# A change to a kernel

A Trainium2 kernel in raw Bass for eight cores. Each change is traced through the code before it is run; then its result is given, and at the end why.

## The inputs

The reference program's inputs, by name, type and shape, before any split over the cores:

~~~text
x: float32 [4, 512, 512]
ctx_1024: float32 [4, 512, 256]
g_xattn: float32 [2]
g_ffn: float32 [2]
L0_xattn_Wq: float32 [128, 256]
L0_xattn_bq: float32 [128]
L0_xattn_Wk: float32 [128, 256]
L0_xattn_bk: float32 [128]
L0_ffn_w_gate_up: float32 [4096, 512]
L0_ffn_w_down: float32 [512, 2048]
L1_xattn_Wq: float32 [512, 2048]
L1_xattn_Wk: float32 [256, 2048]
L1_xattn_Wv: float32 [256, 2048]
L1_xattn_Wo: float32 [2048, 512]
L1_xattn_gq: float32 [128]
L1_xattn_gk: float32 [128]
L1_ffn_gate_w: float32 [512, 8]
L1_ffn_w1: float32 [8, 512, 256]
L1_ffn_b1: float32 [8, 256]
L1_ffn_w2: float32 [8, 256, 512]
L1_ffn_b2: float32 [8, 512]
L1_ffn_shared_w1: float32 [512, 512]
L1_ffn_shared_b1: float32 [512]
L1_ffn_shared_w2: float32 [512, 512]
L1_ffn_shared_b2: float32 [512]
~~~

## The kernel

This version passes the check below. Parts that the changes do not touch are left out, as marked.

~~~python
from contextlib import ExitStack
import numpy as np
from concourse import mybir
F32 = mybir.dt.float32
F32R = mybir.dt.float32r
ALU = mybir.AluOpType
ACT = mybir.ActivationFunctionType
AX_X = mybir.AxisListType.X
CORES = 8
P = 128
B, S, D = 4, 512, 512
N = B * S // CORES
HALVES = S // N
T = N // P
SC = S // P
DC = D // P
CC = 256 // P
INTER = 2048
GCOLS = 256
IC = GCOLS // P
SWIGLU_GROUPS = INTER // GCOLS
H, HD = 16, 128
PAIRS = H // 2
QUADS = H // 4
E = 8
EXPERT_GROUPS = E + 2
EPS = 1e-5
B2_ROWS = 64 + E + 1
TILE = 1024
# ... lines 30 to 36 stand in the diff
    ("g", 2): [("K", 1, 0), ("K", 1, 1)], ("u", 2): [("K", 1, 2), ("K", 1, 3)],
    ("u", 3): [("KT", 1, 0), ("KT", 1, 1)], ("d", 2): [("KT", 1, 2), ("KT", 1, 3)],
    ("g", 4): [("K", 2, 0), ("K", 2, 1)], ("u", 4): [("K", 2, 2), ("K", 2, 3)],
    ("u", 5): [("KT", 2, 0), ("KT", 2, 1)], ("d", 4): [("KT", 2, 2), ("KT", 2, 3)],
    ("g", 6): [("K", 3, 0), ("K", 3, 1)], ("u", 6): [("K", 3, 2), ("K", 3, 3)],
    ("d", 6): [("KT", 3, j) for j in range(4)],
}
SWIGLU_ORDER = []
for _g in range(SWIGLU_GROUPS + 1):
    for _block in ([("g", _g), ("u", _g)] if _g < SWIGLU_GROUPS else []) + ([("d", _g - 1)] if _g else []):
        SWIGLU_ORDER += [_block] + SWIGLU_FILL.get(_block, [])
# ... lines 48 to 64 left out
GAP_FILL = [("V", 2, t) for t in range(4)] + [("V", 3, t) for t in range(4)]
# ... lines 66 to 68 left out
OUT_FIRST = {h: [(h - 1, t) for t in range(T)] for h in range(1, H)}
# ... lines 70 to 72 left out
OUT_ORDER = [x for h in range(1, H - 1) for x in OUT_FIRST[h]] + OUT_EARLY + OUT_FIRST[H - 1] + OUT_LAST
# ... lines 74 to 78 left out
ATTENTION_TILES = [("Wq", 1)] + [x for p in range(2, PAIRS) for x in (("Wq", p), ("Wo", p - 2))] + [
    ("Wo", PAIRS - 2), ("Wo", PAIRS - 1)]
EXPERT_TILES = [("w1", 0)] + [x for g in range(1, EXPERT_GROUPS) for x in (("w1", g), ("w2", g - 1))] + [
    ("w2", EXPERT_GROUPS - 1)]
LAST_PARTS = [(t, slice(0, D)) for t in range(T - 1)] + [(T - 1, slice(n * D // 2, (n + 1) * D // 2)) for n in range(2)]
# ... lines 84 to 101 left out
def expert_parts(g):
    return LAST_PARTS if g == EXPERT_GROUPS - 1 else [(t, slice(0, D)) for t in range(T)]
def f32(ap):
    return ap.bitcast(F32)
def build(nc, x_in, ctx_in, wa_in, wkv_in, wb_in, wc_in, wd_in, cols_in, gate_in, b2_in, out):
    ctx = ExitStack()
    with ctx:
        def sb(name, shape, dt=F32):
            return ctx.enter_context(nc.sbuf_tensor(name, shape, dt))
        def sem(name):
            return ctx.enter_context(nc.semaphore(name))
        X = sb("X", [P, T, D])
        XN = sb("XN", [P, T, D])
        P32 = XN
        RAW = sb("RAW", [P, RAW_SLOTS, TILE])
        SQ = sb("SQ", [P, 4 * (HD + 1)])
        SQ_K = SQ[:, :].rearrange("p (h d) -> p h d", h=4)
        IDENT = sb("IDENT", [P, P])
        COLS = sb("COLS", [P, NCOL])
        GATE_RAW = sb("GATE_RAW", [P, DC, E])
        with nc.sbuf_tensor("LAST_ROWS", [P, 2, CC, P], F32R) as LAST_ROWS:
            pass
        B2_RAW = sb("B2_RAW", [B2_ROWS, D])
        TRI = sb("TRI", [P, E, E])
# ... lines 126 to 142 left out
        SQ_Q = sb("SQ_Q", [P, 2, HD + 1])
        RQ = sb("RQ", [P, 2, 2, T])
        XTh = sb("XTh", [P, DC, N], F32R)
        XTl = sb("XTl", [P, DC, N], F32R)
# ... lines 147 to 150 left out
        KT = sb("KT", [P, H * 2 * S], F32R)
# ... lines 152 to 155 left out
        PS = ctx.enter_context(nc.psum_tensor("PS", [P, 8, 512], F32))
# ... lines 157 to 164 left out
        warm = sem("warm")
        setup, cols_ld, tanh_done, gqk_done, ln_shift = (sem(n) for n in ("setup", "cols_ld", "tanh_done", "gqk_done", "ln_shift"))
        x_ld = [sem(f"x_ld{t}") for t in range(T)]
        raw_ld = [sem(f"raw_ld{k}") for k in range(RAW_SLOTS)]
        w_hi, w_lo = sem("w_hi"), [sem("w_lo_pool"), sem("w_lo_vector")]
        ctx_ld = [sem(f"ctx_ld{c}") for c in range(CC)]
        ctx_hi, ctx_lo, wa_hi, wa_lo = (sem(n) for n in ("ctx_hi", "ctx_lo", "wa_hi", "wa_lo"))
        ln_stat, ln_mv, ln_ve, ln_rstd, ln_xn, ln_tr, ln_hi, ln_lo = (
            sem("ln_" + n) for n in ("stat", "mv", "ve", "rstd", "xn", "tr", "hi", "lo"))
        kv_mm = sem("kv_mm")
        kv_free = {bank: sem(f"kv_free{bank}") for bank in (0, 1, 2, 3, 6, 7)}
        k_cp, k_pow, k_sum, k_eps, k_rms, k_norm, v_hi, kt_hi = (sem(n) for n in ("k_cp", "k_pow", "k_sum", "k_eps", "k_rms", "k_norm", "v_hi", "kt_hi"))
        a_qk_mm, a_qk_hi, a_qk_lo, a_e_mm, a_max, a_exp, a_rsum, a_nrm, a_t_mm, a_t_hi, a_t_lo, a_o_mm, a_acc = (
            sem("a_" + n) for n in ("qk_mm", "qk_hi", "qk_lo", "e_mm", "max", "exp", "rsum", "nrm", "t_mm", "t_hi", "t_lo",
                                    "o_mm", "acc"))
        g_mm, u_mm, silu, h32, h_hi, h_lo, d_mm, b_acc = (
            sem("b_" + n) for n in ("g_mm", "u_mm", "silu", "h32", "h_hi", "h_lo", "d_mm", "acc"))
        q_mm, q_cp, q_pow, q_sq, qt_mm, q_hi, q_lo, vq, rq, s_mm, c_max, c_nb, c_exp, c_rsum, c_nrm, c_t_mm, c_t_hi, c_t_lo = (
            sem("c_" + n) for n in ("q_mm", "q_cp", "q_pow", "q_sq", "qt_mm", "q_hi", "q_lo", "vq", "rq", "s_mm", "max", "nb", "exp", "rsum", "nrm",
                                    "t_mm", "t_hi", "t_lo"))
        pv_mm, o_hi, o_lo, wo_mm, c_acc = (sem("c_" + n) for n in ("pv_mm", "o_hi", "o_lo", "wo_mm", "acc"))
        last_rows = sem("last_rows")
        gate_ld, b2_zero, gate_hi, gate_lo, b2_hi, b2_lo, tri = (
# ... lines 188 to 193 stand in the diff
            kind, k = tile
            if kind in ("K", "V"):
                return wkv_in[k, "KV".index(kind)]
            if kind in ("g", "u", "d"):
                return wb_in[k, "gud".index(kind)]
            if kind in ("Wq", "Wo"):
                return wc_in[k, ("Wq", "Wo").index(kind)]
            return wd_in[k, ("w1", "w2").index(kind)]
        def tile_done(tile):
            kind, k = tile
            return {"K": (kv_mm, 0), "V": (kv_mm, 0), "g": (g_mm, k + 1), "u": (u_mm, k + 1), "d": (d_mm, T * (k + 1)),
                    "Wq": (q_mm, 2 * k + 2), "Wo": (wo_mm, max(wo_count(2 * k + j, t) for j in range(2) for t in range(T)) if kind == "Wo" else 0), "w1": (e1_mm, IC * (k + 1)),
# ... lines 206 to 209 left out
        def parts(tile):
            slot = TILE_AT[tile] % RING
            return W_hi[:, slot, :], W_lo[:, slot, :]
        def wait_tile(pe, tile):
            i = TILE_AT[tile]
            pe.wait_ge(w_lo[LO_ON_VECTOR[i]], lo_count(i))
        def tile_hi(act, i):
# ... lines 217 to 220 left out
            nc.scalar.activation(W_hi[:, i % RING, :], RAW[:, slot, :], ACT.Copy).then_inc(w_hi, 1)
# ... lines 222 to 225 left out
        def lo_after(eng, ops, tile):
            i = TILE_AT[tile] + RING
            if i < len(TILES) and LO_ON_VECTOR[i] == (ops is nc.vector):
                tile_lo(eng, ops, i)
        def tile_after(act, tile):
            i = TILE_AT[tile] + RING
            if i < len(TILES):
                tile_hi(act, i)
# ... lines 234 to 246 left out
        def ln_minus_mean(pool, k, t):
            pool.wait_ge(ln_rstd, T * k + t + 1)
            nc.gpsimd.tensor_scalar(SHIFT[:, t:t + 1], MV[:, t, 0:1], RSTD[:, t:t + 1], -1.0, ALU.mult,
                                    ALU.mult).then_inc(ln_shift, 1)
        def ln_scale_scalar(act, t, shifts):
            act.wait_ge(ln_shift, shifts)
            nc.scalar.activation(XN[:, t, :], X[:, t, :], ACT.Identity, bias=SHIFT[:, t:t + 1],
                                 scale=RSTD[:, t:t + 1]).then_inc(ln_xn, 1)
        def ln_scale(dve, k, t):
            dve.wait_ge(ln_rstd, T * k + t + 1)
            nc.vector.tensor_scalar(XN[:, t, :], X[:, t, :], MV[:, t, 0:1], RSTD[:, t:t + 1], ALU.subtract,
                                    ALU.mult).then_inc(ln_xn, 1)
        def ln_transpose(pe, k, t):
            pe.wait_ge(ln_xn, T * k + t + 1)
            for c in range(DC):
                last = nc.tensor.transpose(PS[:, LN_BANKS[k][t], c * P:(c + 1) * P], XN[:, t, c * P:(c + 1) * P], IDENT[:, :])
            last.then_inc(ln_tr, 1)
        def ln_tile(k, t):
            rows = slice(t * P, (t + 1) * P)
            return PS[:, LN_BANKS[k][t], :].rearrange("p (c n) -> p c n", c=DC), XTh[:, :, rows], XTl[:, :, rows]
        def ln_hi_part(act, k, t):
            bank, hi, _ = ln_tile(k, t)
            act.wait_ge(ln_tr, T * k + t + 1)
            nc.scalar.activation(hi, bank, ACT.Copy).then_inc(ln_hi, 1)
        def ln_lo_part(dve, k, t):
            bank, hi, lo = ln_tile(k, t)
            dve.wait_ge(ln_hi, T * k + t + 1)
            nc.vector.tensor_tensor(lo, bank, f32(hi), ALU.subtract).then_inc(ln_lo, 1)
        def kv_products(pe, task, which):
            kind, q, t = task
            wh, wl = parts((kind, q))
            rows = slice(t * P, (t + 1) * P)
            for k in which:
# ... lines 280 to 283 left out
                x, w = ((CTh, wh), (CTl, wh), (CTh, wl))[k]
                for c in range(CC):
                    stationary = LAST_ROWS[:, k % 2, c, :] if task == GAP_FILL[7] else x[:, c, rows]
                    last = nc.tensor.matmul(PS[:, KV_BANK[kv_at(task)], :], stationary, w[:, c * 512:(c + 1) * 512],
                                            start=c == 0 and k == 0, stop=c == CC - 1 and k == 2)
            return last
        def ln_scale_half(dve, n):
            part = slice(n * 2 * P, (n + 1) * 2 * P)
            dve.wait_ge(ln_rstd, T * 4)
            nc.vector.tensor_scalar(XN[:, 1, part], X[:, 1, part], MV[:, 1, 0:1], RSTD[:, 1:2], ALU.subtract,
                                    ALU.mult).then_inc(ln_xn, 1)
        def ln_transpose_half(pe, n):
            pe.wait_ge(ln_xn, T * 3 + 2 + n)
            for c in (2 * n, 2 * n + 1):
                last = nc.tensor.transpose(PS[:, HALF_BANKS[n], c * P:(c + 1) * P], XN[:, 1, c * P:(c + 1) * P], IDENT[:, :])
            last.then_inc(ln_tr, 1)
        def ln_half(n):
            cs, rows = slice(2 * n, 2 * n + 2), slice(P, 2 * P)
            bank = PS[:, HALF_BANKS[n], :].rearrange("p (c n) -> p c n", c=DC)
            return bank[:, cs], XTh[:, cs, rows], XTl[:, cs, rows]
        def ln_hi_half(act, n):
            bank, hi, _ = ln_half(n)
            act.wait_ge(ln_tr, T * 3 + 2 + n)
            nc.scalar.activation(hi, bank, ACT.Copy).then_inc(ln_hi, 1)
        def ln_lo_half(dve, n):
            bank, hi, lo = ln_half(n)
            dve.wait_ge(ln_hi, T * 3 + 2 + n)
            nc.vector.tensor_tensor(lo, bank, f32(hi), ALU.subtract).then_inc(ln_lo, 1)
        def kv_tensor(pe, task):
# ... lines 313 to 319 left out
            if task in (("V", 1, 2), ("V", 1, 3)):
                pe.wait_ge(ln_lo, t - 1)
            if kv_done(n) > 1:
                pe.wait_ge(kv_free[bank], kv_done(n) - 1)
            if kind == "KT":
                for c in range(SC):
                    pe.wait_ge(k_norm, SC * q + c + 1)
                    last = nc.tensor.transpose(PS[:, bank, c * P:(c + 1) * P], K32[:, c, t * HD:(t + 1) * HD], IDENT[:, :])
# ... lines 328 to 331 left out
        def kv_scalar(act, task):
# ... lines 333 to 336 left out
            if kind == "K":
                nc.scalar.activation(K32[:, t, :], bank, ACT.Copy).then_inc(kv_free[KV_BANK[n]], 1)
            elif kind == "KT":
                nc.scalar.activation(keys(4 * q + t)[0], bank, ACT.Copy, scale=GQK[:, 0:1]).then_inc(kt_hi, 1)
            else:
                nc.scalar.activation(values(q)[0][:, t, :], bank, ACT.Copy).then_inc(v_hi, 1)
# ... lines 343 to 348 left out
        def kv_vector(dve, task):
# ... lines 350 to 359 left out
            elif kind == "KT":
                kh, kl = keys(4 * q + t)
                dve.wait_ge(kt_hi, kv_count("KT", task))
                nc.vector.scalar_tensor_tensor(kl, bank, GQK[:, 0:1], f32(kh), ALU.mult, ALU.subtract).then_inc(
# ... lines 364 to 368 left out
        def k_scale(pool, q, t):
# ... lines 370 to 374 left out
            nc.gpsimd.tensor_tensor(k, k, RK[:, t, :].unsqueeze(2).to_broadcast([P, 4, HD]), ALU.mult).then_inc(k_norm, 1)
# ... lines 376 to 383 left out
        Hh, Hl = (QH[:, k, :].rearrange("p (i n) -> p i n", i=IC) for k in range(2))
        Qh, Ql = (QH[:, k, :].rearrange("p (h n) -> p h n", h=2) for k in range(2))
        def head_parts(h):
            at = 2 * S * h
            return KT[:, at:at + N], KT[:, at + N:at + 2 * N]
        EH = [[KT[:, 2048 * s + 512 * k:2048 * s + 512 * (k + 1)].rearrange("p (i n) -> p i n", i=IC) for k in range(2)]
              for s in range(2)]
        GW = KT[:, 4096:4096 + DC * 2 * E].rearrange("p (c e) -> p c e", c=DC)
        GWh, GWl = GW[:, :, 0:E], GW[:, :, E:2 * E]
        B2, GT = KT[0:B2_ROWS, 5120:5632], KT[0:B2_ROWS, 6144:6144 + N]
        B2_LO, GT_LO = slice(32, 32 + E + 1), slice(64, 64 + E + 1)
        def expert_bank(g, n):
            return E2_BANK[g % 2] + n if n < T else E2_BANK[1 - g % 2]
        BIAS = [COLS[:, COL_BQ:COL_BQ + 1], COLS[:, COL_BK:COL_BK + 1]]
        QK_PARTS = [(0, slice(0, S), 2), (1, slice(0, S // 2), 3), (1, slice(S // 2, S), 0)]
        GATE_BANK, UP_BANK = [6, 4], [7, 5]
        Q_BANK, O_BANK, S_BANK, T_BANK = 2, 3, 4, 6
# ... lines 401 to 406 stand in the diff
        RANK = SQ[:, 16:32].rearrange("p (t e) -> p t e", t=T)
        GATES = SQ[:, 192:384].rearrange("p (t k e) -> p t k e", t=T, k=3)
        GS = SQ[:, 50:66].rearrange("p (t e) -> p t e", t=T)
        LGT = SQ[0:2 * E, 128:128 + N]
        LMAX, GSUM = SQ[:, 66:68], SQ[:, 68:70]
        CMP, CEQ = (SQ[:, 192 + 128 * k:320 + 128 * k].rearrange("p (t e j) -> p t e j", t=T, e=E) for k in range(2))
        def load_context(eng, c):
            eng.dma_start(RAW[:, 0, c * S:(c + 1) * S], ctx_in[:, c * S:(c + 1) * S]).then_inc(ctx_ld[c], 16)
        with nc.Block() as block:
            @block.sync
            def _(sp):
                sp.dma_start(RAW[:, 1, 0:512], wa_in).then_inc(raw_ld[1], 16)
                load_context(sp, 1)
                sp.dma_start(COLS[:, :], cols_in).then_inc(cols_ld, 16)
                for c in range(CC):
                    sp.wait_ge(ctx_ld[c], 16)
                for i, tile in enumerate(TILES):
# ... lines 424 to 434 left out
                    if tile == ("Wo", 2):
                        sp.wait_ge(b2_zero, 1)
                        for k in range(3):
                            sp.dma_start(B2_RAW[32 * k:32 * k + E + 1, :], b2_in).then_inc(gate_ld, 16)
# ... lines 439 to 443 left out
            def _(pool):
                nc.gpsimd.memset(IDENT[:, :], 0.0).then_inc(setup, 1)
                pool.wait_ge(setup, 1)
                nc.gpsimd.affine_select(out=IDENT[:, :], in_=IDENT[:, :], compare_op=ALU.not_equal, fill=1.0,
# ... lines 448 to 452 left out
                nc.gpsimd.memset(SQ_Q[:, :, HD:HD + 1], HD * EPS).then_inc(vq, 1)
                nc.gpsimd.memset(TRI[:, :, :], 1.0).then_inc(tri, 1)
                pool.wait_ge(tri, 1)
                nc.gpsimd.affine_select(out=TRI[:, :, :], in_=TRI[:, :, :], compare_op=ALU.is_gt, fill=0.0, base=0,
                                        pattern=[[1, E], [-1, E]], channel_multiplier=0).then_inc(tri, 1)
                def tile_after(tile):
                    lo_after(pool, nc.gpsimd, tile)
# ... lines 460 to 467 left out
                ln_minus_mean(pool, 0, 0)
                ln_rsqrt(pool, 0, 1)
                ln_minus_mean(pool, 0, 1)
# ... lines 471 to 474 left out
                pool.wait_ge(ln_xn, T * 2)
                tile_after(("V", 0))
                k_scale(pool, 0, 0)
                k_scale(pool, 0, 1)
                tile_after(("V", 1))
                for kind, *which in EVAC_ORDER:
                    if kind == "K":
                        k_scale(pool, *which)
                    elif kind == "split":
                        if which[0] == ("d", SWIGLU_GROUPS - 2):
# ... lines 485 to 487 left out
                                ln_rsqrt(pool, 2, t)
                            pool.wait_ge(ln_xn, T * 3)
                        tile_after(which[0])
                tile_after(("V", 2))
                query_rms(0)
                tile_after(("Wq", 0))
                pool.wait_ge(kv_mm, kv_at(GAP_FILL[7]) + 1)
                nc.gpsimd.memset(B2_RAW[:, :], 0.0).then_inc(b2_zero, 1)
                query_rms(1)
                tile_after(("V", 3))
# ... lines 498 to 507 stand in the diff
                for tile in EXPERT_TILES:
                    tile_after(tile)
            @block.scalar
            def _(act):
                load_context(act, 0)
                for c in range(CC):
                    act.wait_ge(ctx_ld[c], 16)
                    nc.scalar.activation(CTh[:, c, :], RAW[:, 0, c * S:(c + 1) * S], ACT.Copy).then_inc(ctx_hi, 1)
                act.wait_ge(cols_ld, 16)
                nc.scalar.activation(TG[:, :], COLS[:, 0:4], ACT.Tanh).then_inc(tanh_done, 1)
# ... lines 518 to 525 left out
                def attention_hi(c):
                    act.wait_ge(a_t_mm, c + 1)
                    nc.scalar.activation(APTh[:, c, :], PS[:, 4 + c, :], ACT.Copy).then_inc(a_t_hi, 1)
                attention_exp(0)
                attention_exp(1)
                ln_scale_scalar(act, 0, 1)
# ... lines 532 to 542 left out
                ln_scale_scalar(act, 1, 2)
# ... lines 544 to 549 left out
                tile_after(act, ("V", 0))
# ... lines 551 to 559 left out
                tile_after(act, ("V", 1))
                def hidden_hi(g):
# ... lines 562 to 564 left out
                    nc.scalar.activation(QH[:, 0, :], PS[:, UP_BANK[g % 2], :], ACT.Copy).then_inc(h_hi, 1)
                for block_ in EVAC_ORDER:
                    kind, g = block_[:2]
                    if kind == "split":
                        tile_after(act, g)
# ... lines 570 to 584 left out
                def copy_queries(p, t):
                    act.wait_ge(q_mm, T * p + t + 1)
                    if p:
                        act.wait_ge(qt_mm, p)
                    pair = slice(t * 2 * HD, (t + 1) * 2 * HD)
                    nc.scalar.activation(Q32[:, pair], PS[:, query_bank(p, t), pair], ACT.Copy).then_inc(q_cp, 1)
                def square_queries(p, t):
# ... lines 592 to 594 left out
                    pair = slice(t * 2 * HD, (t + 1) * 2 * HD)
                    nc.scalar.activation(SQ_Q[:, :, 0:HD], Q32[:, pair].rearrange("p (j d) -> p j d", j=2), ACT.Square).then_inc(q_pow, 1)
                def split_queries(p):
                    act.wait_ge(qt_mm, p + 1)
                    if p:
                        act.wait_ge(s_mm, T * 2 * p)
                    nc.scalar.activation(QH[:, 0, :], PS[:, Q_BANK, :], ACT.Copy).then_inc(q_hi, 1)
# ... lines 602 to 606 left out
                def head_hi(h):
                    act.wait_ge(pv_mm, h + 1)
                    nc.scalar.activation(head_parts(h)[0], PS[:, O_BANK, 0:N], ACT.Copy).then_inc(o_hi, 1)
# ... lines 610 to 614 left out
                tile_after(act, ("V", 2))
# ... lines 616 to 628 left out
                for h in range(H):
                    if h:
                        head_hi(h - 1)
                    for j in range(2):
# ... lines 633 to 635 left out
                        nc.scalar.activation(CP[:, 0, 512 * j:512 * (j + 1)], PS[:, T_BANK + j, :], ACT.Copy).then_inc(c_t_hi, 1)
                    for tile in FIRST_RELEASES.get(h, []):
                        tile_after(act, tile)
                    if h == 0:
                        tile_after(act, ("Wq", 0))
                    if h + 1 < H:
                        exps(h + 1, 0)
                    if 0 < h < H - QUERY_LEAD and h % 2 == 0:
                        copy_queries((h + QUERY_LEAD) // 2, 1)
                        square_queries((h + QUERY_LEAD) // 2, 1)
                    if h + 1 < H:
# ... lines 647 to 651 left out
                    if h + QUERY_LEAD < H and h % 2:
                        copy_queries((h + QUERY_LEAD) // 2, 0)
                        square_queries((h + QUERY_LEAD) // 2, 0)
                    for tile in SECOND_RELEASES.get(h, []):
                        tile_after(act, tile)
                    if h and h % 2 == 0 and h + 2 < H:
                        split_queries(h // 2 + 1)
                    if h == 0:
                        tile_after(act, ("V", 3))
                    if h == 8:
                        act.wait_ge(gate_ld, 64)
                        act.wait_ge(s_mm, T * 7)
                        nc.scalar.activation(GWh, GATE_RAW[:, :, :], ACT.Copy).then_inc(gate_hi, 1)
                head_hi(H - 1)
                act.wait_ge(warm, 2)
# ... lines 667 to 694 stand in the diff
                    if g == 2:
                        nc.scalar.activation(B2, B2_RAW[:, :], ACT.Copy).then_inc(b2_hi, 1)
                    if g == 3:
                        act.wait_ge(gt_mm, 1)
                        nc.scalar.activation(GT, PS[0:B2_ROWS, GT_BANK, 0:N], ACT.Copy).then_inc(gt_hi, 1)
                    if g:
                        tile_after(act, ("w2", g - 1))
            @block.vector
            def _(dve):
                dve.wait_ge(raw_ld[1], 16)
# ... lines 705 to 712 left out
                dve.wait_ge(cols_ld, 16)
                nc.vector.tensor_scalar(GQK[:, :], COLS[:, COL_GQ:COL_GQ + 1], COLS[:, COL_GK:COL_GK + 1], float(np.sqrt(HD)),
                                        ALU.mult, ALU.mult).then_inc(gqk_done, 1)
# ... lines 716 to 722 left out
                def attention_norm(t):
# ... lines 724 to 726 left out
                    nc.vector.tensor_scalar(AP32[:, t, :], AP32[:, t, :], RSUM[:, t:t + 1], None, ALU.mult).then_inc(a_nrm, 1)
# ... lines 728 to 747 left out
                for t in range(T):
                    ln_lo_part(dve, 0, t)
                def residual(t, done, value, gate, acc, bank=0):
                    dve.wait_ge(done, value)
                    nc.vector.scalar_tensor_tensor(X[:, t, :], PS[:, bank + t, :], TG[:, gate:gate + 1], X[:, t, :], ALU.mult,
# ... lines 753 to 762 left out
                ln_scale(dve, 1, 0)
                kv_vector(dve, ("V", 1, 2))
                ln_scale(dve, 1, 1)
                kv_vector(dve, ("V", 1, 3))
                ln_lo_part(dve, 1, 0)
                ln_lo_part(dve, 1, 1)
# ... lines 769 to 776 left out
                for block_ in EVAC_ORDER:
# ... lines 778 to 782 left out
                    elif kind == "u":
# ... lines 784 to 786 left out
                        nc.vector.tensor_tensor(up, SIL, up, ALU.mult).then_inc(h32, 1)
# ... lines 788 to 799 left out
                for t in range(T):
                    ln_scale(dve, 2, t)
# ... lines 802 to 804 left out
                for t in range(T):
                    ln_lo_part(dve, 2, t)
                for task in GAP_FILL[2:4]:
                    kv_vector(dve, task)
                def query_sums(p, t):
# ... lines 810 to 815 left out
                    nc.vector.tensor_reduce(VQ.rearrange("p (j t) -> p t j", j=2)[:, t, :], SQ_Q[:, :, :], AX_X,
                                            ALU.add).then_inc(q_sq, 1)
                def queries_lo(p):
                    dve.wait_ge(q_hi, p + 1)
                    nc.vector.tensor_tensor(QH[:, 1, :], PS[:, Q_BANK, :], f32(QH[:, 0, :]), ALU.subtract).then_inc(q_lo, 1)
                def maximum(h, t):
# ... lines 822 to 829 left out
                    nc.vector.tensor_scalar(NB[:, t:t + 1], NMAX[:, t:t + 1], RQ[:, h // 2 % 2, h % 2, t:t + 1], None,
                                            ALU.mult).then_inc(c_nb, 1)
                def normalise(h):
                    for t in range(T):
# ... lines 834 to 839 left out
                        nc.vector.tensor_scalar(P32[:, t, :], PS[:, S_BANK + t, :], RSUM[:, t:t + 1], None, ALU.mult).then_inc(c_nrm, 1)
                def probs_lo(h, j):
                    half = slice(512 * j, 512 * (j + 1))
# ... lines 843 to 845 left out
                def head_lo(h):
                    dve.wait_ge(o_hi, h + 1)
                    hi, lo = head_parts(h)
                    nc.vector.tensor_tensor(lo, PS[:, O_BANK, 0:N], f32(hi), ALU.subtract).then_inc(o_lo, 1)
# ... lines 850 to 859 left out
                for h in range(H):
# ... lines 861 to 865 left out
                    if h + 1 < H:
# ... lines 867 to 869 left out
                    if h + 1 < H:
                        normalise(h + 1)
                    if h == 0:
                        queries_lo(1)
                    if h + QUERY_LEAD < H:
                        query_sums((h + QUERY_LEAD) // 2, (h + 1) % 2)
                    if h and h % 2 == 0 and h + 2 < H:
                        queries_lo(h // 2 + 1)
                    if h == 8:
                        dve.wait_ge(gate_hi, 1)
                        nc.vector.tensor_tensor(GWl, GATE_RAW[:, :, :], f32(GWh), ALU.subtract).then_inc(gate_lo, 1)
# ... lines 881 to 894 stand in the diff
                steps = [0]
                def step(ins):
                    steps[0] += 1
                    ins.then_inc(gate_step, 1)
                    dve.wait_ge(gate_step, steps[0])
                def rank_logits():
                    dve.wait_ge(lg_mm, 1)
                    dve.wait_ge(tri, 2)
                    stacked = PS[:, LG_BANK, 0:T * 2 * E].rearrange("p (t k e) -> p t e k", t=T, k=2)
                    step(nc.vector.tensor_reduce(LOG, stacked, AX_X, ALU.add))
                    every = [P, T, E, E]
                    mine, other = LOG.unsqueeze(3).to_broadcast(every), LOG.unsqueeze(2).to_broadcast(every)
                    nc.vector.tensor_tensor(CMP, other, mine, ALU.is_gt)
                    step(nc.vector.tensor_tensor(CEQ, other, mine, ALU.is_equal))
                    step(nc.vector.tensor_tensor(CEQ, CEQ, TRI[:, :, :].unsqueeze(1).to_broadcast(every), ALU.mult))
# ... lines 910 to 913 left out
                    nc.vector.tensor_tensor(LOG, LOG, LMAX.unsqueeze(2).to_broadcast([P, T, E]), ALU.subtract).then_inc(lg, 1)
                def gate_weights():
                    dve.wait_ge(gate_exp, 1)
                    step(nc.vector.tensor_tensor(RANK, LOG, RANK, ALU.mult))
# ... lines 918 to 920 left out
                    nc.vector.memset(GATES[:, :, :, E:E + 1], 1.0)
                    thrice = [P, T, 3, E]
                    step(nc.vector.tensor_tensor(GATES[:, :, :, 0:E], RANK.unsqueeze(2).to_broadcast(thrice),
                                                 LMAX.unsqueeze(2).unsqueeze(3).to_broadcast(thrice), ALU.mult))
                    step(nc.vector.tensor_scalar(GS, GATES[:, :, 0, 0:E], TG[:, 3:4], None, ALU.mult))
# ... lines 926 to 930 left out
                def add_expert(g):
                    for n, (t, part) in enumerate(expert_parts(g)):
# ... lines 933 to 936 left out
                        nc.vector.scalar_tensor_tensor(X[:, t, part], PS[:, expert_bank(g, n), part], gate, X[:, t, part],
                                                       ALU.mult, ALU.add).then_inc(d_acc, 1)
                for g in range(EXPERT_GROUPS):
# ... lines 940 to 947 left out
                    if g == 4:
                        dve.wait_ge(gt_hi, 1)
                        nc.vector.tensor_tensor(GT[GT_LO], PS[GT_LO, GT_BANK, 0:N], f32(GT[GT_LO]), ALU.subtract).then_inc(gt_lo, 1)
                    lo_after(dve, nc.vector, ("w1", g))
# ... lines 952 to 956 left out
            def _(pe):
                def keep_warm(products, bank):
                    for _ in range(products):
                        nc.tensor.matmul(PS[:, bank, 0:P], IDENT[:, :], IDENT[:, :], start=True, stop=True)
                pe.wait_ge(setup, 4)
                keep_warm(WARM_UP, 0)
                for j, cols, bank in QK_PARTS:
                    for sem_, value, w, rows, c in ((ctx_hi, 1, WAh, CTh, 0), (wa_lo, 1, WAl, CTh, 0), (ctx_hi, 2, WAh, CTh, 1),
                                                    (wa_lo, 1, WAl, CTh, 1), (ctx_lo, 1, WAh, CTl, 0), (ctx_lo, 2, WAh, CTl, 1)):
                        pe.wait_ge(sem_, value)
                        if sem_ is ctx_hi:
                            pe.wait_ge(wa_hi, 1)
                        last = nc.tensor.matmul(PS[:, bank, cols], w[:, c, j * P:(j + 1) * P], rows[:, c, cols],
                                                start=c == 0 and sem_ is ctx_hi, stop=c == CC - 1 and sem_ is ctx_lo)
                    last.then_inc(a_qk_mm, 1)
                for q, k in ((QKh, QKh), (QKl, QKh), (QKh, QKl)):
                    if q is k:
                        pe.wait_ge(a_qk_hi, 3)
                    else:
                        pe.wait_ge(a_qk_lo, 1 if q is QKl else 3)
                    for t in range(SC):
                        last = nc.tensor.matmul(PS[:, 4 + t, :], q[:, 0, t * P:(t + 1) * P], k[:, 1, :], start=q is k, stop=k is QKl)
                        if k is QKl:
# ... lines 980 to 982 left out
                for c in range(SC):
                    for t in range(SC):
                        if c == 0:
                            pe.wait_ge(a_nrm, t + 1)
                        last = nc.tensor.transpose(PS[:, 4 + c, t * P:(t + 1) * P], AP32[:, t, c * P:(c + 1) * P], IDENT[:, :])
# ... lines 988 to 996 left out
                for t in range(T):
                    rows = slice(t * P, (t + 1) * P)
                    pe.wait_ge(ln_hi, t + 1)
                    for x, a in ((XTh, APTh), (XTh, APTl), (XTl, APTh)):
                        if x is XTl:
                            pe.wait_ge(ln_lo, t + 1)
                        for c in range(DC):
                            if t == 0 and a is APTh and x is XTh:
                                pe.wait_ge(a_t_hi, c + 1)
                            if t == 0 and c == 0 and a is APTh and x is XTh:
                                pe.wait_ge(a_t_lo, 1)
                            if t == 1 and c == 0 and a is APTh and x is XTh:
                                pe.wait_ge(a_t_lo, 2)
                            if t == 0 and a is APTl:
# ... lines 1011 to 1020 left out
                pe.wait_ge(ln_lo, T * 2)
                pe.wait_ge(a_acc, T)
                for block_ in SWIGLU_ORDER:
# ... lines 1024 to 1028 left out
                    wh, wl = parts(block_)
                    if kind == "d":
                        pe.wait_ge(h_lo, g + 1)
                        for t in range(T):
                            rows = slice(t * P, (t + 1) * P)
# ... lines 1034 to 1041 left out
                    for i in range(IC):
                        for c in range(DC):
                            w = slice(c * GCOLS + i * P, c * GCOLS + (i + 1) * P)
                            last = three(nc, PS[:, bank, i * N:(i + 1) * N], wh[:, w], wl[:, w], XTh[:, c, :], XTl[:, c, :],
                                         c == 0, c == DC - 1)
                    last.then_inc(g_mm if kind == "g" else u_mm, 1)
                def queries(p, t):
                    bank = query_bank(p, t)
                    if bank == O_BANK:
                        pe.wait_ge(kv_free[O_BANK], KV_BANK.count(O_BANK))
# ... lines 1052 to 1056 left out
                    wh, wl = parts(("Wq", p))
                    rows = slice(t * P, (t + 1) * P)
                    for c in range(DC):
                        w = slice(c * 2 * HD, (c + 1) * 2 * HD)
                        last = three(nc, PS[:, bank, t * 2 * HD:(t + 1) * 2 * HD], XTh[:, c, rows], XTl[:, c, rows], wh[:, w],
                                     wl[:, w], c == 0, c == DC - 1)
                    last.then_inc(q_mm, 1)
                def queries_t(p):
                    pe.wait_ge(q_cp, T * (p + 1))
                    for j in range(2):
                        for t in range(T):
                            last = nc.tensor.transpose(PS[:, Q_BANK, j * N + t * P:j * N + (t + 1) * P],
                                                       Q32[:, (2 * t + j) * HD:(2 * t + j + 1) * HD], IDENT[:, :])
                    last.then_inc(qt_mm, 1)
                def scores(h):
                    kh, kl = keys(h)
                    pe.wait_ge(q_lo, h // 2 + 1)
                    for t in range(T):
                        if h:
                            pe.wait_ge(c_nrm, T * (h - 1) + t + 1)
                        rows = slice(t * P, (t + 1) * P)
                        three(nc, PS[:, S_BANK + t, :], Qh[:, h % 2, rows], Ql[:, h % 2, rows], kh, kl, True, True).then_inc(s_mm, 1)
                def probs_t(h):
                    for j in range(2):
                        if h:
                            pe.wait_ge(c_t_lo, 2 * (h - 1) + j + 1)
                        for c in range(2):
                            for t in range(T):
                                if j == 0:
                                    pe.wait_ge(c_nrm, T * h + t + 1)
                                last = nc.tensor.transpose(PS[:, T_BANK + j, c * N + t * P:c * N + (t + 1) * P],
                                                           P32[:, t, (2 * j + c) * P:(2 * j + c + 1) * P], IDENT[:, :])
                        last.then_inc(c_t_mm, 1)
                def heads_out(h):
                    vh, vl = values(h // 4)
                    d = slice(h % 4 * HD, (h % 4 + 1) * HD)
# ... lines 1093 to 1096 left out
                    for c in range(SC):
                        pe.wait_ge(c_t_lo, 2 * h + c // 2 + 1)
                        last = three(nc, PS[:, O_BANK, 0:N], vh[:, c, d], vl[:, c, d], PTh[:, c, :], PTl[:, c, :], c == 0,
                                     c == SC - 1)
                    last.then_inc(pv_mm, 1)
                def out_product(h, t):
                    wait_tile(pe, ("Wo", h // 2))
                    wh, wl = parts(("Wo", h // 2))
                    w = slice(h % 2 * D, (h % 2 + 1) * D)
# ... lines 1106 to 1108 left out
                    rows = slice(t * P, (t + 1) * P)
                    hi, lo = head_parts(h)
                    nc.tensor.matmul(PS[:, t, :], hi[:, rows], wh[:, w], start=h == 0, stop=False)
                    nc.tensor.matmul(PS[:, t, :], hi[:, rows], wl[:, w], start=False, stop=False)
                    pe.wait_ge(o_lo, h + 1)
                    nc.tensor.matmul(PS[:, t, :], lo[:, rows], wh[:, w], start=False, stop=h == H - 1).then_inc(wo_mm, 1)
# ... lines 1115 to 1119 left out
                pe.wait_ge(kv_free[Q_BANK], KV_BANK.count(Q_BANK))
                for t in range(T):
                    pe.wait_ge(ln_lo, T * 2 + t + 1)
# ... lines 1123 to 1132 left out
                for h in range(H):
                    if h == H - 1:
# ... lines 1135 to 1137 left out
                    if h + 1 < H:
                        scores(h + 1)
                    if h and h + QUERY_LEAD < H:
# ... lines 1141 to 1147 left out
                    if h and h % 2 == 0 and h + 2 < H:
                        queries_t(h // 2 + 1)
                    if h:
                        heads_out(h)
                for product in OUT_LAST:
                    out_product(*product)
                def expert_in(g):
                    wait_tile(pe, ("w1", g))
                    if g >= 2:
                        pe.wait_ge(e_lo, g - 1)
                    wh, wl = parts(("w1", g))
                    for i in range(IC):
                        for c in range(DC):
                            w = slice(c * GCOLS + i * P, c * GCOLS + (i + 1) * P)
# ... lines 1162 to 1184 stand in the diff
                    pe.wait_ge(e_lo, g + 1)
                    wh, wl = parts(("w2", g))
                    hh, hl = EH[g % 2]
                    for n, (t, part) in enumerate(expert_parts(g)):
                        rows = slice(t * P, (t + 1) * P)
                        if n >= T:
                            pe.wait_ge(d_acc, T * g)
                        elif g >= 2:
                            pe.wait_ge(d_acc, T * (g - 2) + t + 1)
                        for i in range(IC):
                            w = slice(i * D + part.start, i * D + part.stop)
                            last = three(nc, PS[:, expert_bank(g, n), part], hh[:, i, rows], hl[:, i, rows], wh[:, w], wl[:, w],
                                         i == 0, i == IC - 1 and not last_g)
# ... lines 1198 to 1218 stand in the diff
                        pe.wait_ge(lgt, 1)
                        for t in range(T):
                            last = nc.tensor.transpose(PS[:, LG_BANK, t * 2 * E:(t + 1) * 2 * E], LGT[:, t * P:(t + 1) * P],
                                                       IDENT[0:2 * E, 0:2 * E])
                        last.then_inc(lg_mm, 1)
                    if g == 3:
                        pe.wait_ge(gates, 1)
                        for t in range(T):
                            last = nc.tensor.transpose(PS[0:B2_ROWS, GT_BANK, t * P:(t + 1) * P],
                                                       GATES[:, t].rearrange("p k e -> p (k e)")[:, 0:B2_ROWS], IDENT[:, :])
# ... lines 1229 to 1233 left out
def layout(inputs):
# ... lines 1235 to 1239 left out
    quads = [slice(q * 4 * HD, (q + 1) * 4 * HD) for q in range(QUADS)]
    wkv = np.stack([np.stack([chunks(a["L1_xattn_Wk"][:, s], CC), chunks(a["L1_xattn_Wv"][:, s], CC)]) for s in quads])
    gate_up, w_down = a["L0_ffn_w_gate_up"], a["L0_ffn_w_down"]
    wb = np.stack([np.stack([chunks(gate_up[g * GCOLS:(g + 1) * GCOLS].T, DC),
                             chunks(gate_up[INTER + g * GCOLS:INTER + (g + 1) * GCOLS].T, DC),
                             chunks(w_down[:, g * GCOLS:(g + 1) * GCOLS].T, IC)]) for g in range(SWIGLU_GROUPS)])
    pairs = [slice(h * 2 * HD, (h + 1) * 2 * HD) for h in range(PAIRS)]
    wc = np.stack([np.stack([chunks(a["L1_xattn_Wq"][:, s], DC), chunks(a["L1_xattn_Wo"][s], 2)]) for s in pairs])
    halves = [slice(k * GCOLS, (k + 1) * GCOLS) for k in range(2)]
    w1, w2, b1 = ([shared[0], *experts, shared[1]] for experts, shared in (
# ... lines 1250 to 1252 left out
    wd = np.stack([np.stack([chunks(u, DC), chunks(v, IC)]) for u, v in zip(w1, w2)])
    gates = [np.broadcast_to(g, (P,)) for g in (a["g_xattn"][0], a["g_ffn"][0], a["g_xattn"][1], a["g_ffn"][1])]
    cols = np.stack([*gates, a["L0_xattn_bq"], a["L0_xattn_bk"], a["L1_xattn_gq"], a["L1_xattn_gk"],
                     *(v[i * P:(i + 1) * P] for v in b1 for i in range(IC))], axis=1)
    gate_w = a["L1_ffn_gate_w"].reshape(DC, P, E).transpose(1, 0, 2)
# ... lines 1258 to 1260 left out
    return [{"x": np.ascontiguousarray(a["x"][c // HALVES, c % HALVES * N:(c % HALVES + 1) * N]),
             "ctx_t": np.ascontiguousarray(ctx_t[c // HALVES]), **same} for c in range(CORES)]
def kernel(**inputs):
# ... lines 1264 to 1268 left out
    out = nc.dram_tensor("out", (N, D), F32, kind="ExternalOutput").ap()
# ... lines 1270 to 1272 left out
~~~

## The check

Each version is built for the chip and then run in the instruction-level simulator with its race detector on. The run must end, and the outputs must be finite and agree with the reference within bounds. A version can fail by a data race, a semaphore race, a deadlock, NaN or inf, wrong values, a read of memory that it has not written, or a refusal by the build. The simulator fills memory that was never written with NaN and refuses most reads of bytes that still belong to an earlier tile.

## Change 1, to the kernel above

~~~diff
--- before.py
+++ after.py
@@ -30,7 +30,7 @@
 COL_BQ, COL_BK, COL_GQ, COL_GK, COL_B1 = 4, 5, 6, 7, 8
 NCOL = COL_B1 + EXPERT_GROUPS * IC
 RAW_SLOTS, RING = 3, 4
-WARM_UP, KEEP_WARM = 9, (7, 1)
+WARM_UP, KEEP_WARM = 9, (2, 1)
 SWIGLU_FILL = {
     ("g", 0): [("K", 0, 2), ("K", 0, 3)],
     ("u", 1): [("KT", 0, 0), ("KT", 0, 1)], ("d", 0): [("KT", 0, 2), ("KT", 0, 3)],
@@ -188,6 +188,7 @@
             sem("d_" + n) for n in ("gate_ld", "b2_zero", "gate_hi", "gate_lo", "b2_hi", "b2_lo", "tri"))
         lgt_mm, lgt, lg_mm, lg, gate_exp, gate_step, gates, gt_mm, gt_hi, gt_lo = (
             sem("d_" + n) for n in ("lgt_mm", "lgt", "lg_mm", "lg", "gate_exp", "gate_step", "gates", "gt_mm", "gt_hi", "gt_lo"))
+        e_bias, e_t_mm = sem("d_e_bias"), sem("d_e_t_mm")
         e1_mm, e32, e_hi, e_lo, e2_mm, d_acc, stored = (
             sem("d_" + n) for n in ("e1_mm", "e32", "e_hi", "e_lo", "e2_mm", "acc", "stored"))
         def tile_source(tile):
@@ -401,6 +402,9 @@
         LG_BANK, GT_BANK, E1_BANK, E2_BANK = 0, 1, [2, 3], [4, 6]
         def query_bank(p, t):
             return O_BANK if (p, t) == (1, 1) else Q_BANK
+        ROW_BIAS = SQ_Q.rearrange("p j d -> p (j d)")[:, 0:GCOLS]
+        ONES = SQ[:, 384:384 + P]
+        FIRST_BANK = [E1_BANK[0], E2_BANK[1] + 1]
         E32 = [PS[:, bank, :] for bank in E1_BANK]
         Q32 = SQ
         LOG = SQ[:, 0:16].rearrange("p (t e) -> p t e", t=T)
@@ -498,10 +502,16 @@
                 for h in range(H):
                     if h > 1 and h % 2 and h + 1 < H:
                         query_rms((h + 1) // 2)
+                    if h == H - 3:
+                        pool.wait_ge(cols_ld, 16)
+                        for i in range(IC):
+                            nc.gpsimd.tensor_scalar(ROW_BIAS[:, i * P:(i + 1) * P], IDENT[:, :],
+                                                    COLS[:, COL_B1 + i:COL_B1 + i + 1], None, ALU.mult).then_inc(e_bias, 1)
+                        pool.wait_ge(qt_mm, PAIRS)
+                        nc.gpsimd.memset(ONES, 1.0).then_inc(e_bias, 1)
                     for tile in FIRST_RELEASES.get(h, []) + SECOND_RELEASES.get(h, []):
                         tile_after(tile)
                 ln_rsqrt(pool, 3, 0)
-                ln_minus_mean(pool, 3, 0)
                 ln_rsqrt(pool, 3, 1)
                 tile_after(("Wo", PAIRS - 2))
                 tile_after(("Wo", PAIRS - 1))
@@ -667,28 +677,35 @@
                 nc.scalar.activation(WARM[:, 0:1], ONE[:, 0:1], ACT.Gelu).then_inc(warm, 1)
                 tile_after(act, ("Wo", PAIRS - 2))
                 def expert_hi(g):
-                    act.wait_ge(e32, IC * (g + 1))
+                    if g:
+                        act.wait_ge(e32, IC * (g + 1))
+                    else:
+                        act.wait_ge(e_t_mm, 1)
                     if g >= 2:
                         act.wait_ge(e2_mm, T * (g - 1))
                     nc.scalar.activation(EH[g % 2][0].rearrange("p i n -> p (i n)"), E32[g % 2], ACT.Copy).then_inc(e_hi, 1)
-                ln_scale_scalar(act, 0, 3)
                 ln_hi_part(act, 3, 0)
                 for n in range(2):
                     ln_hi_half(act, n)
                 tile_after(act, ("Wo", PAIRS - 1))
+                for t in range(T):
+                    act.wait_ge(e1_mm, t + 1)
+                    nc.scalar.activation(XN[:, t, 0:GCOLS], PS[:, FIRST_BANK[t], 0:GCOLS], ACT.Gelu).then_inc(e32, 1)
+                act.wait_ge(lgt_mm, 1)
+                nc.scalar.activation(LGT, PS[0:2 * E, GT_BANK, 0:N], ACT.Copy).then_inc(lgt, 1)
                 for g in range(EXPERT_GROUPS):
-                    for i in range(IC):
+                    for i in range(IC) if g else ():
                         act.wait_ge(e1_mm, IC * g + i + 1)
                         if i == 0:
                             act.wait_ge(e1_mm, IC * g + IC)
                         b1 = COL_B1 + IC * g + i
                         nc.scalar.activation(E32[g % 2][:, i * N:(i + 1) * N], E32[g % 2][:, i * N:(i + 1) * N], ACT.Gelu,
                                              bias=COLS[:, b1:b1 + 1]).then_inc(e32, 1)
+                    if g == 0:
+                        tile_after(act, ("w1", 0))
                     expert_hi(g)
-                    if g == 0:
-                        act.wait_ge(lgt_mm, 1)
-                        nc.scalar.activation(LGT, PS[0:2 * E, GT_BANK, 0:N], ACT.Copy).then_inc(lgt, 1)
-                    tile_after(act, ("w1", g))
+                    if g:
+                        tile_after(act, ("w1", g))
                     if g == 1:
                         act.wait_ge(lg, 1)
                         nc.scalar.activation(LOG, LOG, ACT.Exp).then_inc(gate_exp, 1)
@@ -881,14 +898,15 @@
                 head_lo(H - 1)
                 for t in range(T):
                     residual(t, wo_mm, wo_count(H - 1, t), 2, c_acc)
+                    if t:
+                        ln_scale(dve, 3, 0)
                     dve.wait_ge(c_acc, t + 1)
                     ln_stats(dve, 3, t)
                     dve.wait_ge(ln_mv, T * 3 + t + 1)
                     nc.vector.tensor_scalar(VE[:, t:t + 1], MV[:, t, 1:2], EPS, None, ALU.add).then_inc(ln_ve, 1)
+                ln_lo_part(dve, 3, 0)
                 for n in range(2):
-                    dve.wait_ge(ln_xn, T * 3 + 1)
                     ln_scale_half(dve, n)
-                ln_lo_part(dve, 3, 0)
                 for n in range(2):
                     ln_lo_half(dve, n)
                 lo_after(dve, nc.vector, ("Wo", PAIRS - 2))
@@ -1162,23 +1180,41 @@
                             last = three(nc, PS[:, E1_BANK[g % 2], i * N:(i + 1) * N], wh[:, w], wl[:, w], XTh[:, c, :],
                                          XTl[:, c, :], c == 0, c == DC - 1)
                         last.then_inc(e1_mm, 1)
-                def first_expert_in():
-                    wait_tile(pe, ("w1", 0))
+                        if (g, i) == (1, 0):
+                            first_expert_transpose()
+                def first_expert_bias():
+                    pe.wait_ge(e_bias, IC + 1)
+                    for t in range(T):
+                        nc.tensor.matmul(PS[:, FIRST_BANK[t], 0:GCOLS], ONES, ROW_BIAS, start=True, stop=False)
+                def first_expert_hi(t, c):
                     wh, wl = parts(("w1", 0))
+                    stationary = XTh[:, c, t * P:(t + 1) * P]
+                    pe.wait_ge(ln_hi, T * 3 + 1 if t == 0 else T * 3 + 2 + c // 2)
+                    for w in (wh, wl):
+                        nc.tensor.matmul(PS[:, FIRST_BANK[t], 0:GCOLS], stationary, w[:, c * GCOLS:(c + 1) * GCOLS],
+                                         start=False, stop=False)
+                def first_expert_lo(t):
+                    wh, wl = parts(("w1", 0))
+                    for c in range(DC):
+                        pe.wait_ge(ln_lo, T * 3 + 1 if t == 0 else T * 3 + 2 + c // 2)
+                        last = nc.tensor.matmul(PS[:, FIRST_BANK[t], 0:GCOLS], XTl[:, c, t * P:(t + 1) * P],
+                                                wh[:, c * GCOLS:(c + 1) * GCOLS], start=False, stop=c == DC - 1)
+                    last.then_inc(e1_mm, 1)
+                def first_expert_transpose():
+                    pe.wait_ge(e32, T)
                     for i in range(IC):
-                        region = PS[:, E1_BANK[0], i * N:(i + 1) * N]
-                        for c in range(DC):
-                            w = slice(c * GCOLS + i * P, c * GCOLS + (i + 1) * P)
-                            if i == 0:
-                                pe.wait_ge(ln_hi, T * 3 + 2 + c // 2)
-                            nc.tensor.matmul(region, wh[:, w], XTh[:, c, :], start=c == 0, stop=False)
-                            nc.tensor.matmul(region, wl[:, w], XTh[:, c, :], start=False, stop=False)
-                        for c in range(DC):
-                            w = slice(c * GCOLS + i * P, c * GCOLS + (i + 1) * P)
-                            if i == 0:
-                                pe.wait_ge(ln_lo, T * 3 + 2 + c // 2)
-                            last = nc.tensor.matmul(region, wh[:, w], XTl[:, c, :], start=False, stop=c == DC - 1)
-                        last.then_inc(e1_mm, 1)
+                        for t in range(T):
+                            last = nc.tensor.transpose(PS[:, E1_BANK[0], i * N + t * P:i * N + (t + 1) * P],
+                                                       XN[:, t, i * P:(i + 1) * P], IDENT[:, :])
+                    last.then_inc(e_t_mm, 1)
+                def logits(t):
+                    rows = slice(t * P, (t + 1) * P)
+                    for c in range(DC):
+                        for x in (XTh, XTl):
+                            last = nc.tensor.matmul(PS[0:2 * E, GT_BANK, rows], GW[:, c, :], x[:, c, rows],
+                                                    start=c == 0 and x is XTh, stop=c == DC - 1 and x is XTl)
+                    if t == T - 1:
+                        last.then_inc(lgt_mm, 1)
                 def expert_out(g):
                     last_g = g == EXPERT_GROUPS - 1
                     wait_tile(pe, ("w2", g))
@@ -1198,21 +1234,23 @@
                         if last_g:
                             last = nc.tensor.matmul(PS[:, expert_bank(g, n), part], GT[:, rows], B2[:, part], start=False, stop=True)
                         last.then_inc(e2_mm, 1)
-                keep_warm(KEEP_WARM[0], Q_BANK)
+                first_expert_bias()
+                keep_warm(KEEP_WARM[0], O_BANK)
                 ln_transpose(pe, 3, 0)
-                keep_warm(KEEP_WARM[1], Q_BANK)
+                keep_warm(KEEP_WARM[1], O_BANK)
+                wait_tile(pe, ("w1", 0))
+                for c in range(DC):
+                    first_expert_hi(0, c)
                 for n in range(2):
                     ln_transpose_half(pe, n)
-                first_expert_in()
+                first_expert_lo(0)
                 pe.wait_ge(gate_lo, 1)
                 pe.wait_ge(c_acc, T)
-                for t in range(T):
-                    rows = slice(t * P, (t + 1) * P)
-                    for c in range(DC):
-                        for x in (XTh, XTl):
-                            last = nc.tensor.matmul(PS[0:2 * E, GT_BANK, rows], GW[:, c, :], x[:, c, rows],
-                                                    start=c == 0 and x is XTh, stop=c == DC - 1 and x is XTl)
-                last.then_inc(lgt_mm, 1)
+                logits(0)
+                for c in range(DC):
+                    first_expert_hi(1, c)
+                first_expert_lo(1)
+                logits(1)
                 for g in range(1, EXPERT_GROUPS):
                     expert_in(g)
                     if g == 1:
~~~

### Trace

1. The diff, in order.
 - `KEEP_WARM` goes from (7, 1) to (2, 1).
 - New semaphores `e_bias` and `e_t_mm`.
 - New views: `ROW_BIAS` (SQ_Q flattened, columns 0:256), `ONES` (SQ 384:512), `FIRST_BANK` = [2, 7].
 - Pool at h = 13 builds `ROW_BIAS` and `ONES`; `ln_minus_mean(pool, 3, 0)` goes.
 - ACT: `ln_scale_scalar(act, 0, 3)` goes; two Gelus go from banks 2 and 7 to XN; the LGT copy and the `("w1", 0)` release move earlier; `expert_hi(0)` waits `e_t_mm`.
 - DVE: `ln_scale(dve, 3, 0)` is added inside the residual loop; `ln_lo_part(dve, 3, 0)` moves before the halves.
 - PE: expert 0 is computed with tokens on partitions, bias by matmul, then transposed inside `expert_in(1)`; logits are split by t; warm products move to bank 3.

2. Views. SQ_Q is [P, 2, 129], so 258 flat columns, of which 0:256 are taken. SQ has 4*129 = 516 columns, so 384:512 fits. Neighbours in SQ: LGT is 128:384, GATES 192:384, CMP 192:320, CEQ 320:448. Does CEQ clobber `ONES`? It shares 384:448. CEQ is written in `rank_logits` after `dve.wait_ge(lg_mm, 1)`, and `lg_mm` follows the bias matmuls on PE. The Trainium skill's TensorE page says matmuls start and complete in program order, so the `ONES` reads are over. The overlap is harmless.

3. Pool overwriting SQ_Q. After Pool's memset of its constant columns, its users are `square_queries` (ACT write) and `query_sums` (DVE reduce, increments `q_sq`). At h = 13 Pool first runs `query_rms((13+1)//2)` = `query_rms(7)`, the last of 8 pairs. Its body is left out; it consumes the VQ sums of pair 7, whose reduce is the last read of SQ_Q. The constant column HD is also overwritten, but no later pair needs it. The order rests on `query_rms` waiting for those sums.

4. Pool overwriting SQ 384:512, which is Q32. Readers are `square_queries` (ordered as in step 3) and `queries_t`. `pool.wait_ge(qt_mm, PAIRS)` asks for 8; `queries_t` increments once per pair, and pair 7 is issued at PE h = 12 (12//2+1 = 7). Its `q_cp` wait is 16, so all copies precede it. Could this new wait stall Pool's releases at h = 13 and form a cycle? PE at h = 12 deals with heads near 11 and 12, hence Wo 5; its ring predecessor four tiles back is Wo 3, finished around head 8. The release tables are left out, but nothing printed ties `queries_t(7)` to a release at h = 13.

5. Pool operands. `tensor_scalar` reads IDENT and a [P,1] column of COLS, all SBUF. COLS is covered by `pool.wait_ge(cols_ld, 16)`. IDENT was completed by Pool itself; an earlier Pool wait on `kv_mm` comes from PE work after `pe.wait_ge(setup, 4)`, so it has landed. `e_bias` rises 2 + 1 = 3 = IC + 1, exactly PE's wait, so no partial meeting is possible. `cols` index COL_B1 + i with i = 0, 1 is group 0.

6. Bias values. ROW_BIAS block i is diag(b_i). ONES^T times it gives every token row b[f] for f = 0..255. Both operands are F32, as in `keep_warm`. `start=True, stop=False` opens one group in bank 2 and one in bank 7. The PSUM page says `first_mm` clears its whole bank, but these are different banks and later matmuls have `start=False`. Precision and sign agree with `bias=COLS[...]`.

7. Are banks 2 and 7 free when the bias is written? Bank 2: the last DVE read is `queries_lo(7)`, and PE's `scores(14)` waited `q_lo` 8. Bank 7 is T_BANK + 1: `heads_out(15)` waits `c_t_lo` 2*15+1+1 = 32, which follows the ACT copy and DVE subtraction. Bank 3 for warm products: `out_product(15, t)` waits `o_lo` 16, after both reads of O_BANK. The banks in `LN_BANKS[3]` and `HALF_BANKS` stand in left-out lines. A transpose into 2, 3 or 7 would destroy something. If 0 and 1 still hold the Wo sums, 4, 5, 6 are the remaining three for three transposes, but this cannot be confirmed here.

8. LN counts. `ln_xn` before is 6. DVE's `ln_scale(dve, 3, 0)` takes it to 7, the halves to 8 and 9; PE waits 7, 8, 9. In the loop at t = 1 the DVE waits `ln_rstd` 7, which Pool gives after `ln_ve` 7 from t = 0, already issued. X[:, 0] and MV[:, 0] were waited through `c_acc` 1 and `ln_mv` 7. The dropped `ln_shift` increment loses its only wait (3) as well. No cycle.

9. DVE now waits in `ln_lo_part(dve, 3, 0)` for `ln_hi` 7 before scaling the halves. Chain: `ln_xn` 7, PE transpose, `ln_tr` 7, ACT `ln_hi_part`. None needs a half. PE then waits for w1 0, whose lo part is released by Wq 7, not by DVE's later `lo_after(("Wo", 6))`, which serves w2 0. Closed.

10. PE trips. t = 0: `first_expert_hi` waits `ln_hi` 7 for c = 0..3; lo waits `ln_lo` 7; `e1_mm` = 1. t = 1: hi waits 8, 8, 9, 9; lo the same; `e1_mm` = 2. That equals `tile_done` for ("w1", 0), so the W slot is refilled only after its last read. XTh rows 0:128 and 128:256 are disjoint, so ACT's half writes do not meet t = 0 reads.

11. ACT Gelu into XN[:, t, 0:256]. Earlier readers of XN are the transposes, which precede `first_expert_lo(0)` on PE; `e1_mm` 1 therefore covers them and the DVE writes. PE's next banks are 1, 7 and 3 while ACT reads 2, and bank 3 while ACT reads 7. No collision.

12. Transposes: after `expert_in(1)` i = 0 (`e1_mm` 3), `pe.wait_ge(e32, T)` is 2. They write bank 2 columns i*256 + t*128 and read XN written by the Gelus, giving features on partitions as E32[0] expects. `expert_hi(0)` waits `e_t_mm` 1. Is there a loop? ACT needs `e1_mm` 2, then `lgt_mm` 1, both before `expert_in(1)`; its ("w1", 0) release needs only `e1_mm` 2 and a load. `e32` stays at 2 per group, so IC*(g+1) holds for g = 1 (4) and g = 9 (20).

13. Logits. `logits(0)` follows `gate_lo` 1 and `c_acc` 2, so bank 1 is free. Its group finishes before `logits(1)` opens columns 128:256; only bits are cleared. `lgt_mm` on the final matmul covers both by in-order completion.

14. Weighing. Counts and layout agree, and every printed buffer reuse has a wait. The riskiest new access is `ONES` over Q32, closed by `pool.wait_ge(qt_mm, PAIRS)` after `query_rms(7)`. The residue is the unseen bank tables. The forecast is a pass.

Verdict before the run: it passes the check (chance of passing: 82 in 100).

### Result

The version passed the check. It also gave the right result on a Trainium2 chip.

## Why change 1 passed

A near version failed with a data race:

~~~text
PsumBankConflict: PSUM bank conflict (core 0): Activation READ(PS) and the earlier PE WRITE(PS) both use PSUM bank 2, partitions 0-31, and nothing orders them: the earlier instruction is PE instruction #1611 and engine Activation is only synchronized with PE instructions through #1599.
Prior Instruction I-4478 :  PE Matmult out=[dt.float32@PS_set+1280:[[4096, 128], [1, 256]]] in=[dt.float32r@W_lo_set+256:[[4096, 128], [1, 256]], dt.float32r@XTh_set+384:[[1024, 128], [1, 128]]] start_tensor_calc=False stop_tensor_calc=False tile_size=(128, 128) tile_position=(0, 0) 
[cut]
~~~

From that version to this one:

~~~diff
--- before.py
+++ after.py
@@ -405,4 +405,5 @@
         ROW_BIAS = SQ_Q.rearrange("p j d -> p (j d)")[:, 0:GCOLS]
         ONES = SQ[:, 384:384 + P]
+        FIRST_BANK = [E1_BANK[0], E2_BANK[1] + 1]
         E32 = [PS[:, bank, :] for bank in E1_BANK]
         Q32 = SQ
@@ -690,5 +691,5 @@
                 for t in range(T):
                     act.wait_ge(e1_mm, t + 1)
-                    nc.scalar.activation(XN[:, t, 0:GCOLS], PS[:, E1_BANK[0], t * GCOLS:(t + 1) * GCOLS], ACT.Gelu).then_inc(e32, 1)
+                    nc.scalar.activation(XN[:, t, 0:GCOLS], PS[:, FIRST_BANK[t], 0:GCOLS], ACT.Gelu).then_inc(e32, 1)
                 act.wait_ge(lgt_mm, 1)
                 nc.scalar.activation(LGT, PS[0:2 * E, GT_BANK, 0:N], ACT.Copy).then_inc(lgt, 1)
@@ -1184,6 +1185,6 @@
                 def first_expert_bias():
                     pe.wait_ge(e_bias, IC + 1)
-                    nc.tensor.matmul(PS[:, E1_BANK[0], :], ONES, ROW_BIAS.unsqueeze(1).to_broadcast([P, T, GCOLS]), start=True,
-                                     stop=False)
+                    for t in range(T):
+                        nc.tensor.matmul(PS[:, FIRST_BANK[t], 0:GCOLS], ONES, ROW_BIAS, start=True, stop=False)
                 def first_expert_hi(t, c):
                     wh, wl = parts(("w1", 0))
@@ -1191,5 +1192,5 @@
                     pe.wait_ge(ln_hi, T * 3 + 1 if t == 0 else T * 3 + 2 + c // 2)
                     for w in (wh, wl):
-                        nc.tensor.matmul(PS[:, E1_BANK[0], t * GCOLS:(t + 1) * GCOLS], stationary, w[:, c * GCOLS:(c + 1) * GCOLS],
+                        nc.tensor.matmul(PS[:, FIRST_BANK[t], 0:GCOLS], stationary, w[:, c * GCOLS:(c + 1) * GCOLS],
                                          start=False, stop=False)
                 def first_expert_lo(t):
@@ -1197,6 +1198,6 @@
                     for c in range(DC):
                         pe.wait_ge(ln_lo, T * 3 + 1 if t == 0 else T * 3 + 2 + c // 2)
-                        last = nc.tensor.matmul(PS[:, E1_BANK[0], t * GCOLS:(t + 1) * GCOLS], XTl[:, c, t * P:(t + 1) * P],
-                                                wh[:, c * GCOLS:(c + 1) * GCOLS], start=False, stop=t == T - 1 and c == DC - 1)
+                        last = nc.tensor.matmul(PS[:, FIRST_BANK[t], 0:GCOLS], XTl[:, c, t * P:(t + 1) * P],
+                                                wh[:, c * GCOLS:(c + 1) * GCOLS], start=False, stop=c == DC - 1)
                     last.then_inc(e1_mm, 1)
                 def first_expert_transpose():
~~~

The version could most easily have broken where ACT runs the Gelu of token tile 0 while PE already multiplies token tile 1. ACT waits only `act.wait_ge(e1_mm, t + 1)`, so at t = 0 PE may be anywhere in `logits(0)` or `first_expert_hi(1, c)`. `FIRST_BANK = [E1_BANK[0], E2_BANK[1] + 1]` = [2, 7] puts the two tiles in different banks.

The near version kept both in bank 2, at columns `t * GCOLS:(t + 1) * GCOLS`. Its message names a PE write at PS+1280 = 2*512 + 256, so tile 1's half of bank 2. XTh+384 = 256 + 128 and W_lo+256 make it c = 1, t = 1, the `wl` product. ACT was synchronized through #1599; 8 logits matmuls and 4 `hi` matmuls later is #1611, so #1599 is likely tile 0's `e1_mm` matmul. The reader is likely tile 0's Gelu; the message does not print it.

The deciding rule, from the Trainium skill's PSUM page and matched by the message: two engines on one bank and quadrant collide even at disjoint columns. That page has measured such pairs to collide on trn2; no chip run of the near version is shown.

The trace in hindsight. The forecast was right. Step 11 decided it: banks 1, 7 and 3 "while ACT reads 2". Step 14 named `ONES` over Q32 as riskiest, yet the near version failed on the bank that step 11 closed.

Some steps were false, none of them on the deciding point. Step 7, "A transpose into 2, 3 or 7 would destroy something": for the half transposes bank 3 would not, since both `keep_warm` calls on `O_BANK` precede them and `expert_in(1)` waits behind the `ln_lo` waits. Nor do banks 0 and 1 still hold a Wo sum at the transposes: `ln_scale(dve, 3, 0)`, which gives `ln_xn` 7, comes after both `residual` calls on DVE. Step 11's "bank 3 while ACT reads 7" leaves out bank 1, which `logits(1)` writes once `e1_mm` is 2; that bank does not meet 7 either. In step 3 only the first constant column (flat column 128) is overwritten; the second, flat column 257, lies outside 0:256.

Steps 3, 4 and 7 rested on left-out lines: the body of `query_rms`, the release tables, `LN_BANKS` and `HALF_BANKS`. The pass settles those doubts for the simulator, and the chip result was right too.

To carry over. When a change lets one engine read the first part of a PSUM result while PE still writes the next part, check that the parts lie in different banks (or at least different quadrants), since disjoint columns of one bank and quadrant do not keep the engines apart.
